# A change to a kernel

A Trainium2 kernel in Tile for eight cores. Each change is traced through the code before it is run; then its result is given, and at the end why.

## The reference

~~~python
import numpy as np
import jax
import jax.numpy as jnp
def _softmax(x, axis=-1):
    return jax.nn.softmax(x, axis=axis)
def _gelu(x):
    return jax.nn.gelu(x, approximate=True)
def _silu(x):
    return jax.nn.silu(x)
def _sigmoid(x):
    return jax.nn.sigmoid(x)
def _layernorm(x, axis=-1, eps=1e-05):
    m = jnp.mean(x, axis=axis, keepdims=True)
    v = jnp.var(x, axis=axis, keepdims=True)
    return (x - m) / jnp.sqrt(v + eps)
def _scatter_add(tgt, idx, src, axis=0):
    return tgt.at[idx].add(src)
def _segment_sum(src, seg, n):
    return jax.ops.segment_sum(src, seg, n)
kernel_name = 'mk_macaron_d1_jaxref_r8_ae141d'
def setup_float32(seed: int=0):
    np.random.seed(seed)
    _w = jnp.asarray
    def _L0_attn_setup():
        import jax, jax.numpy as jnp
        import numpy as np
        B, T, D, H, R = (4, 512, 128, 16, 32)
        DH = D // H
        key = jax.random.key(0)
        ks = jax.random.split(key, 5)
        s = 0.02
        return {'x': jax.random.normal(ks[0], (B, T, D), dtype=jnp.float32), 'Wq': jax.random.normal(ks[1], (D, D), dtype=jnp.float32) * s, 'bq': jnp.zeros((D,), dtype=jnp.float32), 'Wd': jax.random.normal(ks[2], (D, R), dtype=jnp.float32) * s, 'bd': jnp.zeros((R,), dtype=jnp.float32), 'Wu': jax.random.normal(ks[3], (R, 2 * D), dtype=jnp.float32) * s, 'bu': jnp.zeros((2 * D,), dtype=jnp.float32), 'Wo': jax.random.normal(ks[4], (D, D), dtype=jnp.float32) * s, 'bo': jnp.zeros((D,), dtype=jnp.float32)}
    _L0_attn_in = _L0_attn_setup()
    def _L0_ffn_setup():
        import jax, jax.numpy as jnp
        import numpy as np
        D_MODEL = 128
        D_FF = 512
        NUM_EXPERTS = 8
        TOP_K = 2
        BATCH = 4
        SEQ = 256
        key = jax.random.key(0)
        ks = jax.random.split(key, 8)
        s = 0.02
        x = jax.random.normal(ks[0], (BATCH, SEQ, D_MODEL), dtype=jnp.float32)
        router_w = jax.random.normal(ks[1], (D_MODEL, NUM_EXPERTS), dtype=jnp.float32) * s
        router_b = jnp.zeros((NUM_EXPERTS,), dtype=jnp.float32)
        W1 = jax.random.normal(ks[2], (NUM_EXPERTS, D_MODEL, D_FF), dtype=jnp.float32) * s
        b1 = jnp.zeros((NUM_EXPERTS, D_FF), dtype=jnp.float32)
        W2 = jax.random.normal(ks[3], (NUM_EXPERTS, D_FF, D_MODEL), dtype=jnp.float32) * s
        b2 = jnp.zeros((NUM_EXPERTS, D_MODEL), dtype=jnp.float32)
        return {'x': x, 'router_w': router_w, 'router_b': router_b, 'W1': W1, 'b1': b1, 'W2': W2, 'b2': b2}
    _L0_ffn_in = _L0_ffn_setup()
    _d = {'L0_attn_x': _L0_attn_in['x'], 'L0_attn_Wq': _L0_attn_in['Wq'], 'L0_attn_bq': _L0_attn_in['bq'], 'L0_attn_Wd': _L0_attn_in['Wd'], 'L0_attn_bd': _L0_attn_in['bd'], 'L0_attn_Wu': _L0_attn_in['Wu'], 'L0_attn_bu': _L0_attn_in['bu'], 'L0_attn_Wo': _L0_attn_in['Wo'], 'L0_attn_bo': _L0_attn_in['bo'], 'L0_ffn_router_w': _L0_ffn_in['router_w'], 'L0_ffn_router_b': _L0_ffn_in['router_b'], 'L0_ffn_W1': _L0_ffn_in['W1'], 'L0_ffn_b1': _L0_ffn_in['b1'], 'L0_ffn_W2': _L0_ffn_in['W2'], 'L0_ffn_b2': _L0_ffn_in['b2']}
    _x0 = _d['L0_attn_x']
    _d['L0_attn_x'] = jax.random.normal(jax.random.fold_in(jax.random.key(0), 1), (16, 256, 128), dtype=_x0.dtype)
    del _x0
    return _d
def reference_float32(L0_attn_x, L0_attn_Wq, L0_attn_bq, L0_attn_Wd, L0_attn_bd, L0_attn_Wu, L0_attn_bu, L0_attn_Wo, L0_attn_bo, L0_ffn_router_w, L0_ffn_router_b, L0_ffn_W1, L0_ffn_b1, L0_ffn_W2, L0_ffn_b2):
    def _L0_attn_ref(x, Wq, bq, Wd, bd, Wu, bu, Wo, bo):
        import jax, jax.numpy as jnp
        import numpy as np
        B, T, D, H, R = (4, 512, 128, 16, 32)
        DH = D // H
        b, t = (x.shape[0], x.shape[1])
        q = (x @ Wq + bq).reshape(b, t, H, DH)
        kv = ((x @ Wd + bd) @ Wu + bu).reshape(b, t, H, 2 * DH)
        k, v = (kv[..., :DH], kv[..., DH:])
        q = jax.nn.elu(q) + 1.0
        k = jax.nn.elu(k) + 1.0
        context = jnp.einsum('bthd,bthe->bhde', k, v)
        out = jnp.einsum('bthd,bhde->bthe', q, context)
        k_sum = k.sum(axis=1)
        z = 1.0 / (jnp.einsum('bthd,bhd->bth', q, k_sum) + 1e-06)
        out = out * z[..., None]
        return out.reshape(b, t, D) @ Wo + bo
    def _L0_ffn_ref(x, router_w, router_b, W1, b1, W2, b2):
        import jax, jax.numpy as jnp
        import numpy as np
        D_MODEL = 128
        D_FF = 512
        NUM_EXPERTS = 8
        TOP_K = 2
        BATCH = 4
        SEQ = 256
        logits = jnp.einsum('bsd,de->bse', x, router_w) + router_b
        topk_scores, topk_idx = jax.lax.top_k(logits, TOP_K)
        topk_gates = jax.nn.softmax(topk_scores, axis=-1)
        onehot = jax.nn.one_hot(topk_idx, NUM_EXPERTS, dtype=x.dtype)
        combine = jnp.einsum('bsk,bske->bse', topk_gates, onehot)
        combine_e = jnp.moveaxis(combine, -1, 0)
        def expert_step(acc, params):
            w1, bb1, w2, bb2, c = params
            h = jax.nn.relu(jnp.einsum('bsd,df->bsf', x, w1) + bb1)
            y = jnp.einsum('bsf,fd->bsd', h, w2) + bb2
            return (acc + y * c[..., None], None)
        out, _ = jax.lax.scan(expert_step, jnp.zeros_like(x), (W1, b1, W2, b2, combine_e))
        return out
    x = L0_attn_x
    x = x + 0.5 * _L0_ffn_ref(_layernorm(x, axis=-1), L0_ffn_router_w, L0_ffn_router_b, L0_ffn_W1, L0_ffn_b1, L0_ffn_W2, L0_ffn_b2)
    x = x + _L0_attn_ref(_layernorm(x, axis=-1), L0_attn_Wq, L0_attn_bq, L0_attn_Wd, L0_attn_bd, L0_attn_Wu, L0_attn_bu, L0_attn_Wo, L0_attn_bo)
    x = x + 0.5 * _L0_ffn_ref(_layernorm(x, axis=-1), L0_ffn_router_w, L0_ffn_router_b, L0_ffn_W1, L0_ffn_b1, L0_ffn_W2, L0_ffn_b2)
    return x
_drawn_inputs = setup_float32
def setup_float32(seed=0):
    import zlib
    import numpy as np
    out = dict(_drawn_inputs(seed))
    spreads = {'L0_attn_bq': (0.0, 2.0),
     'L0_attn_bd': (0.0, 0.8),
     'L0_attn_bu': (0.0, 0.314),
     'L0_attn_bo': (0.0, 0.1),
     'L0_ffn_router_b': (0.0, 0.1),
     'L0_ffn_b1': (0.0, 0.372),
     'L0_ffn_b2': (0.0, 0.1)}
    factors = {'L0_attn_Wq': 22.752, 'L0_attn_Wd': 8.0, 'L0_attn_Wu': 8.0}
    for name, (base, spread) in spreads.items():
        noise = np.random.default_rng([zlib.crc32(name.encode()), seed]).standard_normal(out[name].shape)
        drawn = base * np.exp(spread * noise) if base else spread * noise
        out[name] = jnp.asarray(drawn.astype(out[name].dtype))
    for name, factor in factors.items():
        out[name] = (out[name] * factor).astype(out[name].dtype)
    return out
def setup_inputs():
    return {k: jnp.asarray(v).astype(jnp.bfloat16) for k, v in setup_float32(0).items()}
def reference(**inputs):
    out = reference_float32(**{k: v.astype(jnp.float32) for k, v in inputs.items()})
    return jax.tree.map(lambda v: v.astype(jnp.bfloat16), out)
~~~

## The kernel

This version passes the check below.

~~~python
import re
import ml_dtypes
import numpy as np
import concourse.tile as tile
from concourse import bass, mybir
from concourse.libnrt import (
    PhysicalAddress,
    get_dma_mask_from_physical,
    logical_to_physical_core_id,
)
N_CORES = 8
BF = mybir.dt.bfloat16
F32 = mybir.dt.float32
ACTF = mybir.ActivationFunctionType
ALU = mybir.AluOpType
AX = mybir.AxisListType
E = 8
D = 128
FF = 512
H = 16
NB = 2
TJ = 2
R = 32
N_WARM = 6
EULER = float(np.float32(np.e))
POOL_FOLD = (6, 7)
N_DVE = {"a0": 4, "a1": 2, "c0": 3, "c1": 5}
ORDER = """
    0D 1D 2D 3D 9D 4A 7D 14P0 5A 6A 8P1 10P 15D 16P2 11A 12P3 1W4 17D 13A 47P1
    28P3 49P0 48D 18P2 50A 56P4 54P5 30D 115D 20P6 19A 29D 51P1 35D 117D 114D 52P 21A 31D 34D
    64P0 123D 62P2 32D 55A 57D 24P3 75P6 33A 65A 22P7 63D 73P5 58P4 23A 37D 59P 76D 26G 66P2
    74A 67P 38D 83P7 36D 25A 39D 46D 81P6 116D 40D 77P5 118A 41D 84A 98P3 42D 43G 121D 27G
    89P0 53D 119A 78P 82A 60D 122P7 124P 91P1 79D 120A 99A 44P4 85P6 61G 125D 45D 86P 92A 68D
    126P3 106P7 127D 90A 70P4 128D 69G 88D 160P2 71D 166P1 161A 100P0 133D 129D 132D 72G 87D 146P4 93P5
    101A 130D 107D 94P 144P6 108P2 131A 80G 167A 135D 150P0 95D 102P7 96D 147A 109A 103P 136D 145D 97G
    148P5 137D 185P4 134D 151A 138D 110P2 139D 111P 186A 105D 141G 168P0 140D 104D 149A 152P6 113D 193P4 169A
    112D 158P7 219D 179P5 153A 217G 218D 142P0 221D 229P2 220D 180D 187P1 222A 154P6 223A 155P 188A 224D 177P5
    226D 159A 170P3 143D 225P1 156D 227P 171P 178A 162P7 228D 157G 172D 194A 163P 230P 232P5 164D 181P3 233A
    231P4 236A 195P1 165G 235D 234A 209P7 237D 196A 174P6 239P4 238D 182P 173G 175A 240D 189P2 241D 210A 242P5
    183D 190P 176G 244A 197P4 191D 201P3 245A 243P5 198P 184G 202A 249D 203P2 246D 250P7 199D 204A 247P3 192G
    211P5 2W6 251D 248D 212A 253D 205P7 252D 200G 206P 255D 254D 213P3 259D 256A 214P 261D 257A 208D 258A
    260P5 207D 262P 7W2 216D 263A 215D 316P7 351D 349G 350D 264P3 291P5 317A 266D 284P2 353D 265D 352D 292D
    282P4 354A 318P6 285A 341P7 267D 268D 355A 289P5 270D 319A 356D 333P2 358D 324P1 269A 290A 271D 357P6 273D
    359P 272D 361P0 274D 335P3 334A 360D 275D 293P5 276D 283A 362P 336D 364P6 294P 365A 363P2 480G 277D 286P4
    368A 367D 287P 366A 279G 481G 369D 297P3 325A 278D 370D 371P2 310P0 298A 482G 372D 337P1 288D 374P6 373D
    483G 338P 311D 376A 308P4 299P2 484G 377A 295D 375P6 320P3 300A 378D 321P 296G 381D 343P5 309A 342D 379P2
    382P6 326P0 485G 344A 383D 301P4 380D 280P7 327A 385D 486G 302P 384D 345P2 281A 387D 386D 346P 393D 388A
    391D 328P0 322D 389A 329P 390A 303D 392P7 394P 305P5 312P3 330D 395A 304G 313P 331D 306A 396P7 429P4 398D
    449P5 397D 403D 307G 430A 399D 447P0 402D 400D 314D 421P6 401A 448A 423P7 450D 315G 416P3 422A 414P4 405D
    404D 431P0 406D 424A 323G 407D 441P5 408D 456P6 432A 409D 425P7 410D 411G 415D 332G 426P 442A 433P0 427D
    417A 434P 412P5 340D 439P4 435D 413A 418P3 440A 348D 419P 339D 437P0 458P5 457A 420D 443P4 438D 459A 444P
    428G 347D 451P6 445D 452P 446D 472P2 436G 453D 464P5 473A 454D 466P4 465D 474P0 455G 467A 461P6 460P2 475A
    469P5 463D 462D 477P4 471D 468P6 476P2 479D 470D 478D
"""
def input_shard_spec():
    return {"L0_attn_x": (("core_a", "core_b", "hbm"), None, None)}
PE, ACT, DVE, POOL = "pe", "act", "dve", "pool"
def _lat(a, b):
    if a is None:
        return 0
    if a == b:
        return 0 if a == PE else 127
    return 195 if PE in (a, b) else 140
class _Op:
    __slots__ = ("opts", "fn", "deps", "prio", "take", "free", "end", "eng", "at", "bank")
    def __init__(self, opts, fn, deps, prio, take, free, at):
        self.opts, self.fn, self.deps, self.prio = opts, fn, deps, prio
        self.take, self.free, self.at = take, free, at
        self.end = self.eng = None
class _Plan:
    def __init__(self, slots):
        self.ops = []
        self.slots = slots
    def add(self, opts, fn, deps=(), prio=0, take=None, free=None, at=0):
        op = _Op([opts] if isinstance(opts, tuple) else opts, fn, [d for d in deps if d is not None], prio, take, free or [], at)
        self.ops.append(op)
        return op
    def order(self):
        engines = {"P": PE, "A": ACT, "D": DVE, "G": POOL}
        out = []
        for t in ORDER.split():
            i, eng, bank = re.fullmatch(r"(\d+)([A-Z])(\d?)", t).groups()
            if eng == "W":
                out.append((int(i), int(bank)))
                continue
            op = self.ops[int(i)]
            op.eng = engines[eng]
            op.bank = int(bank) if bank else None
            out.append(op)
        return out
def _consts():
    ident = np.eye(128, dtype=np.float32)
    fold = np.eye(128, dtype=np.float32)
    fold[127, :] = -1.0
    fold[:, 127] = 0.0
    iota = np.tile(np.arange(8, dtype=np.float32), (128, 4))
    mask = np.kron(np.eye(16, dtype=np.float32), np.ones((8, 8), np.float32))
    bf = ml_dtypes.bfloat16
    return np.concatenate([ident, fold, iota], axis=1).astype(bf), mask.astype(bf)
def kernel(tc: tile.TileContext, ins: dict, outs: list) -> None:
    nc = tc.nc
    out = outs[0]
    x = ins["L0_attn_x"]
    W1, b1 = ins["L0_ffn_W1"], ins["L0_ffn_b1"]
    W2, b2 = ins["L0_ffn_W2"], ins["L0_ffn_b2"]
    pools = []
    def pool(name, bufs, **kw):
        p = tc.tile_pool(name=name, bufs=bufs, **kw)
        pools.append(p)
        return p.__enter__()
    cst = pool("cst", 1)
    hp = pool("hp", 24)
    tp = pool("tp", 16)
    banks = [pool(f"bank{i}", 1, space=bass.MemoryType.PSUM) for i in range(8)]
    nc.scalar.preload_act_table_set("natural_log_exp_and_others")
    warm = cst.tile([128, 512], BF, name="warm")
    nc.vector.memset(warm[:], 0.0)
    eps_ln = cst.tile([128, 1], F32, name="eps_ln")
    eps_z = cst.tile([128, 1], F32, name="eps_z")
    nc.vector.memset(eps_ln[:], 1e-5)
    nc.vector.memset(eps_z[:], 1e-6 * EULER)
    pw = banks[7].tile([128, 512], F32, name="warm_ps", tag="ps")
    for _ in range(N_WARM):
        nc.tensor.matmul(pw[:], lhsT=warm[:, 0:128], rhs=warm[:], start=True, stop=True)
    xin = [cst.tile([128, TJ, D], BF, name=f"xin{b}") for b in range(NB)]
    ctab = cst.tile([128, 2 * 128 + 32], BF, name="ctab")
    maskt = cst.tile([128, 128], BF, name="maskt")
    w1raw = [cst.tile([128, 2, FF], BF, name=f"w1raw{i}") for i in range(4)]
    w1f = cst.tile([128, E, FF], BF, name="w1f")
    w2 = [cst.tile([128, 2, 4, D], BF, name=f"w2_{i}") for i in range(4)]
    rwr = cst.tile([128, E], BF, name="rwr")
    rwf = cst.tile([128, E], BF, name="rwf")
    b2s = cst.tile([E, D], BF, name="b2s")
    b2h = cst.tile([128, D], BF, name="b2h")
    wqr = cst.tile([128, D], BF, name="wqr")
    wqf = cst.tile([128, D], BF, name="wqf")
    wdr = cst.tile([128, 128], BF, name="wdr")
    wdT = cst.tile([128, 128], BF, name="wdT")
    wur = cst.tile([128, 2 * D], BF, name="wur")
    wkv = cst.tile([128, 2, D], BF, name="wkv")
    wor = cst.tile([128, D], BF, name="wor")
    bob = cst.tile([128, D], BF, name="bob")
    c1, c2 = _consts()
    cd1 = nc.inline_tensor(c1, name="ctab_const")
    cd2 = nc.inline_tensor(c2, name="mask_const")
    def row(ap):
        return ap.rearrange("(o n) -> o n", o=1)
    def load_x(b):
        nc.sync.dma_start(out=xin[b][:], in_=x[b].rearrange("(p j) d -> p j d", j=TJ))
    def load_w1(i):
        nc.sync.dma_start(out=w1raw[i][:], in_=W1[2 * i : 2 * i + 2].rearrange("e k f -> k e f"))
    def load_w2(i):
        nc.sync.dma_start(
            out=w2[i][:], in_=W2[2 * i : 2 * i + 2].rearrange("e (p c) d -> p e c d", c=4)
        )
    load_x(0)
    nc.scalar.dma_start(out=ctab[:], in_=cd1[:])
    nc.sync.dma_start(out=w1raw[0][:, 0, :], in_=W1[0])
    nc.scalar.dma_start(out=w1raw[0][:, 1, :], in_=W1[1])
    load_w2(0)
    load_w1(1)
    load_x(1)
    nc.sync.dma_start(out=b2s[:], in_=b2[:])
    load_w2(1)
    load_w1(2)
    load_w1(3)
    brow = {}
    for e in POOL_FOLD:
        brow[e] = cst.tile([128, FF], BF, name=f"brow{e}")
        nc.sync.dma_start(out=brow[e][:], in_=W1[e, 127:128, :].broadcast_to([128, FF]))
    load_w2(2)
    load_w2(3)
    nc.gpsimd.dma_start(out=rwr[:], in_=ins["L0_ffn_router_w"][:])
    nc.gpsimd.dma_start(out=rwf[127:128, :], in_=row(ins["L0_ffn_router_b"][:]))
    nc.gpsimd.dma_start(out=w1f[127:128, :, :].rearrange("o e f -> o (e f)"), in_=row(b1[:].rearrange("e f -> (e f)")))
    xh = {}
    for key in ("a0", "a1", "b0", "b1", "c0", "c1"):
        xh[key] = cst.tile([128, TJ, D], BF, name=f"xh_{key}")
        if key[0] == "b":
            nc.gpsimd.memset(xh[key][:, :, 127:128], 1.0)
    one = cst.tile([128, TJ, D], BF, name="one")
    avg = cst.tile([128, 128], BF, name="avg")
    nc.gpsimd.memset(one[:], 1.0)
    rest = EULER
    for lo, hi in ((0, 64), (64, 96), (96, 128)):
        part = float(np.float32(np.array(rest / (hi - lo)).astype(ml_dtypes.bfloat16)))
        nc.gpsimd.memset(avg[lo:hi, :], part)
        rest -= part * (hi - lo)
    cbz = {}
    for key in ("a0", "a1", "c0", "c1"):
        cbz[key] = cst.tile([128, TJ, 128], BF, name=f"cb_{key}")
        nc.gpsimd.memset(cbz[key][:], 0.0)
    nc.gpsimd.memset(b2h[:], 0.0)
    vt = []
    for b in range(NB):
        vt.append(cst.tile([128, TJ, D + 1], BF, name=f"vt{b}"))
        nc.gpsimd.memset(vt[b][:, :, 128:129], 1.0)
    nc.gpsimd.memset(wdr[:, R:128], 0.0)
    nc.gpsimd.memset(wdT[:], 0.0)
    nc.gpsimd.memset(wur[:], 0.0)
    nc.gpsimd.memset(wdT[R : R + 1, 127:128], 1.0)
    nc.sync.dma_start(out=wdr[:, 0:R], in_=ins["L0_attn_Wd"][:])
    nc.gpsimd.dma_start(out=wdT[0:R, 127:128], in_=ins["L0_attn_bd"][:].rearrange("(n o) -> n o", o=1))
    nc.sync.dma_start(out=wur[0:R, :], in_=ins["L0_attn_Wu"][:])
    nc.gpsimd.dma_start(out=wur[R : R + 1, :], in_=row(ins["L0_attn_bu"][:]))
    nc.sync.dma_start(out=wqr[:], in_=ins["L0_attn_Wq"][:])
    nc.gpsimd.dma_start(out=wqf[127:128, :], in_=row(ins["L0_attn_bq"][:]))
    nc.sync.dma_start(out=maskt[:], in_=cd2[:])
    nc.sync.dma_start(out=wor[:], in_=ins["L0_attn_Wo"][:])
    nc.sync.dma_start(out=bob[:], in_=row(ins["L0_attn_bo"][:]).broadcast_to([128, D]))
    every = cst.tile([128, NB, N_CORES, TJ * D], BF, name="every")
    ident = ctab[:, 0:128]
    fold = ctab[:, 128:256]
    iota = ctab[:, 256:288]
    mask = maskt[:]
    plan = _Plan({"h": 3, "y": 3, "m": 2})
    T = {}
    W2_AT = [4460, 4460, 6290, 6290, 9480, 9480, 10280, 10280]
    def new(key, p, shape, dt, **kw):
        T[key] = p.tile(shape, dt, name="_".join(str(k) for k in key), **kw)
        return T[key]
    now = {}
    def psum(shape, dt=F32):
        b = now["bank"]
        ps = T.pop(("filled", b), None)
        return banks[b].tile(shape, dt, name="ps", tag="ps") if ps is None else ps
    def bank():
        return psum([128, 512])
    def psmall(key, shape, dt):
        T[key] = psum(shape, dt)
        return T[key]
    def filler(n, b):
        ps = banks[b].tile([128, 512], F32, name="ps", tag="ps")
        for _ in range(n):
            nc.tensor.matmul(ps[:, 0:128], lhsT=warm[:, 0:128], rhs=warm[:, 0:128], start=True, stop=True)
        T["filled", b] = ps
    def copy(eng, out_, in_):
        if eng == ACT:
            nc.scalar.copy(out=out_, in_=in_)
        else:
            nc.vector.tensor_copy(out=out_, in_=in_)
    def mm(n):
        return int(n * 0.516)
    fold_ops = {}
    def fold_w1(e, prio, at):
        if e in POOL_FOLD:
            fold_ops[e] = plan.add(
                (POOL, 1105),
                lambda _: nc.gpsimd.tensor_tensor(
                    out=w1f[0:127, e, :], in0=w1raw[e // 2][0:127, e % 2, :], in1=brow[e][0:127, :], op=ALU.subtract
                ), prio=prio, at=at,
            )
            return
        def f1(_):
            ps = T["fw", e] = bank()
            nc.tensor.matmul(ps[:], lhsT=fold, rhs=w1raw[e // 2][:, e % 2, :], start=True, stop=True)
        m = plan.add((PE, mm(512)), f1, prio=prio, take=("h", ("fw", e)), at=at)
        fold_ops[e] = plan.add(
            [(ACT, 478), (DVE, 598)],
            lambda eng: copy(eng, w1f[0:127, e, :], T["fw", e][0:127, :]),
            [m], prio, free=[("fw", e)],
        )
    def small_fold(key, n, emit, evac, cost, prio, at, deps=()):
        m = plan.add((PE, mm(n)), emit, deps, prio, take=("m", (key,)), at=at)
        return plan.add([(ACT, cost), (DVE, cost + 20)], evac, [m], prio, free=[(key,)])
    def fold_router(prio, at):
        def f(_):
            ps = psmall(("fr",), [128, E], F32)
            nc.tensor.matmul(ps[:], lhsT=fold, rhs=rwr[:], start=True, stop=True)
        return small_fold("fr", 128, f, lambda eng: copy(eng, rwf[0:127, :], T[("fr",)][0:127, :]), 100, prio, at)
    def fold_attn(prio, at):
        def f1(_):
            ps = psmall(("fq",), [128, 128], F32)
            nc.tensor.matmul(ps[:], lhsT=fold, rhs=wqr[:], start=True, stop=True)
        def f2(_):
            ps = psmall(("fd",), [128, 128], F32)
            nc.tensor.matmul(ps[:], lhsT=wdr[:], rhs=fold, start=True, stop=True)
        def f3(_):
            ps = psmall(("fkv",), [128, 256], F32)
            nc.tensor.matmul(ps[:], lhsT=wdT[:], rhs=wur[:], start=True, stop=True)
        a = small_fold("fq", 128, f1, lambda eng: copy(eng, wqf[0:127, :], T[("fq",)][0:127, :]), 180, prio, at)
        b = small_fold("fd", 128, f2, lambda eng: copy(eng, wdT[0:R, 0:127], T[("fd",)][0:R, 0:127]), 180, prio, at)
        def kv_evac(eng):
            w = T[("fkv",)][:].rearrange("p (h t d) -> p t h d", h=H, t=2)
            for t in range(2):
                dst_, src_, scale = wkv[:, t, :].rearrange("p (h d) -> p h d", h=H), w[:, t], (EULER, 1.0)[t]
                if eng == ACT:
                    nc.scalar.activation(out=dst_, in_=src_, func=ACTF.Copy, scale=scale)
                else:
                    nc.vector.tensor_scalar(out=dst_, in0=src_, scalar1=scale, scalar2=None, op0=ALU.mult)
        c = small_fold("fkv", 256, f3, kv_evac, 380, prio, at, [b])
        return [a, c]
    def ln_tiles(u):
        for n, shape in (("st", [128, TJ, 6]), ("mv", [128, TJ, 2]), ("lnv", [128, TJ, 1]), ("rstd", [128, TJ, 1])):
            T[n, u] = cst.tile(shape, F32, name=f"{n}{u}")
        T["xT", u] = cst.tile([128, TJ * 128], BF, name=f"xT{u}")
    def layernorm(u, js, src, sdeps, prio, at=0):
        if ("st", u) not in T:
            ln_tiles(u)
        st, mv, lnv, rstd, xT = (T[n, u] for n in ("st", "mv", "lnv", "rstd", "xT"))
        t = xh[u]
        lo, hi = js[0], js[-1] + 1
        scaled = u[0] == "b"
        sts = [
            plan.add((DVE, 202), lambda _, j=j: nc.vector.bn_stats(out=st[:, j, :], in_=src()[:, j, :]), [sdeps[j]], prio, at=at)
            for j in js
        ]
        ag = [
            plan.add((DVE, 75), lambda _, j=j: nc.vector.bn_aggr(out=mv[:, j, :], in_=st[:, j, :]), [o], prio)
            for j, o in zip(js, sts)
        ]
        a = plan.add(
            (ACT, 188),
            lambda _: nc.scalar.activation(out=lnv[:, lo:hi, :], in_=mv[:, lo:hi, 1:2], func=ACTF.Ln, bias=eps_ln[:]),
            ag, prio,
        )
        if not scaled:
            ones = plan.add(
                (ACT, 95),
                lambda _: nc.scalar.activation(out=t[:, lo:hi, 127:128], in_=lnv[:, lo:hi, :], func=ACTF.Exp, scale=0.5),
                [a], prio,
            )
        a = plan.add(
            (ACT, 95),
            lambda _: nc.scalar.activation(out=rstd[:, lo:hi, :], in_=lnv[:, lo:hi, :], func=ACTF.Exp, scale=-0.5), [a], prio,
        )
        T["rstd_op", u] = a
        tr = []
        key = ("pt", u, lo)
        def trans(j):
            if j == lo:
                psmall(key, [128, len(js) * 128], BF)
            nc.tensor.transpose(T[key][:, (j - lo) * 128 : (j - lo + 1) * 128], t[:, j, :], ident)
        for j in js:
            if scaled:
                ap = [plan.add(
                    (DVE, 256),
                    lambda _, j=j: nc.vector.tensor_scalar(
                        out=t[:, j, 0:127], in0=src()[:, j, 0:127], scalar1=mv[:, j, 0:1], scalar2=rstd[:, j, :],
                        op0=ALU.subtract, op1=ALU.mult,
                    ), [a], prio,
                )]
            else:
                ap = [ones, plan.add(
                    (DVE, 162 if u[0] == "a" else 198),
                    lambda _, j=j: nc.vector.tensor_scalar(
                        out=t[:, j, 0:127], in0=src()[:, j, 0:127], scalar1=mv[:, j, 0:1], scalar2=None, op0=ALU.subtract,
                    ), [ag[j - lo]], prio,
                )]
            tr.append(plan.add((PE, mm(128)), lambda _, j=j: trans(j), ap + tr, prio, take=("m", key) if j == lo else None))
        n = len(js)
        return plan.add(
            [(DVE, 65 + 67 * n), (ACT, 55 + 105 * n)],
            lambda eng: copy(eng, xT[:, lo * 128 : hi * 128], T[key][:]), tr, prio, free=[key],
        )
    def route(u, src, x_op, extra, prio):
        xT = T["xT", u]
        def t_(n, shape, dt=F32):
            return cst.tile(shape, dt, name=f"{n}{u}")
        mx = t_("mx", [128, TJ, 8])
        ix = t_("ix", [128, TJ, 8], mybir.dt.uint32)
        d, ex, den = t_("gd", [128, TJ, 1]), t_("gex", [128, TJ, 1]), t_("gden", [128, TJ, 1])
        g = t_("gg", [128, TJ, 2])
        oh, c, cs = t_("oh", [128, TJ, 2, E]), t_("c", [128, TJ, E]), t_("cs", [128, TJ, E])
        rstd = T["rstd", u]
        cb, cT = cbz[u], t_("cT", [128, TJ * 128], BF)
        acc = t_("acc", [128, TJ, D])
        T["c", u], T["acc", u] = cs, acc
        V = nc.vector
        def logits(_):
            ps = psmall(("pr", u), [128, TJ, E], F32)
            for j in range(TJ):
                nc.tensor.matmul(ps[:, j, :], lhsT=xT[:, j * 128 : (j + 1) * 128], rhs=rwf[:], start=True, stop=True)
        o = plan.add((PE, 20), logits, [*x_op, extra], prio, take=("m", ("pr", u)))
        mo = [
            plan.add((DVE, 77), lambda _, j=j: V.max(out=mx[:, j, :], in_=T["pr", u][:, j, :]), [o], prio, free=[("pr", u)])
            for j in range(TJ)
        ]
        od = plan.add(
            (DVE, 71), lambda _: V.tensor_tensor(out=d[:], in0=mx[:, :, 1:2], in1=mx[:, :, 0:1], op=ALU.subtract), mo, prio
        )
        od = plan.add(
            (DVE, 71), lambda _: V.tensor_tensor(out=d[:], in0=d[:], in1=rstd[:], op=ALU.mult), [od, T["rstd_op", u]], prio
        )
        oe = plan.add((ACT, 95), lambda _: nc.scalar.activation(out=ex[:], in_=d[:], func=ACTF.Exp), [od], prio)
        io = [
            plan.add(
                (DVE, 77),
                lambda _, j=j: V.max_index(out=ix[:, j, :], in_max=mx[:, j, :], in_values=T["pr", u][:, j, :]), [mo[j]], prio,
                free=[("pr", u)],
            )
            for j in range(TJ)
        ]
        o1 = plan.add(
            (DVE, 102),
            lambda _: V.tensor_tensor(
                out=oh[:], in0=iota.rearrange("p (j k e) -> p j k e", j=TJ, k=2),
                in1=ix[:, :, 0:2].unsqueeze(3).broadcast_to([128, TJ, 2, E]), op=ALU.is_equal,
            ), io, prio,
        )
        o2 = plan.add(
            (DVE, 70), lambda _: V.tensor_scalar(out=den[:], in0=ex[:], scalar1=1.0, scalar2=None, op0=ALU.add), [oe], prio
        )
        o2 = plan.add((DVE, 81), lambda _: V.reciprocal(out=g[:, :, 0:1], in_=den[:]), [o2], prio)
        o2 = plan.add(
            (DVE, 71), lambda _: V.tensor_tensor(out=g[:, :, 1:2], in0=g[:, :, 0:1], in1=ex[:], op=ALU.mult), [o2], prio
        )
        o2 = plan.add(
            (DVE, 102),
            lambda _: V.tensor_tensor(
                out=oh[:], in0=oh[:], in1=g[:].unsqueeze(3).broadcast_to([128, TJ, 2, E]), op=ALU.mult
            ), [o1, o2], prio,
        )
        oc = plan.add(
            (DVE, 85), lambda _: V.tensor_tensor(out=c[:], in0=oh[:, :, 0, :], in1=oh[:, :, 1, :], op=ALU.add), [o2], prio
        )
        o_c = plan.add(
            (DVE, 85), lambda _: V.tensor_tensor(out=cs[:], in0=c[:], in1=rstd[:].broadcast_to([128, TJ, E]), op=ALU.mult),
            [oc], prio,
        )
        prio += 300
        o = plan.add((POOL, 136), lambda _: nc.gpsimd.tensor_copy(out=cb[:, :, 0:E], in_=c[:]), [oc], prio)
        def tr(_):
            ps = psmall(("pc", u), [128, TJ * 128], BF)
            for j in range(TJ):
                nc.tensor.transpose(ps[:, j * 128 : (j + 1) * 128], cb[:, j, :], ident)
        o = plan.add((PE, 132), tr, [o], prio, take=("m", ("pc", u)))
        o = plan.add([(DVE, 198), (ACT, 264)], lambda eng: copy(eng, cT[:], T["pc", u][:]), [o], prio, free=[("pc", u)])
        T["cT", u] = cT
        return o_c, o
    def ffn(u, src, x_op, route_ops, prio, folds=None, dst=None):
        xT, c, acc = T["xT", u], T["c", u], T["acc", u]
        prev = [None] * TJ
        early = N_DVE[u] > 2
        first = 1 if early else 0
        if early:
            accd = cst.tile([128, TJ, D], F32, name=f"accd{u}")
            prevd = [None] * TJ
        for e in range(E):
            pr = prio + 10 * e
            wv = w1f[:, e, :].rearrange("k (p c) -> k c p", c=4)
            def up(s, e=e, wv=wv):
                ph = T["ph", u, e, s] = bank()[:].rearrange("p (f t) -> p f t", f=2)
                for f in range(2):
                    nc.tensor.matmul(ph[:, f, :], lhsT=wv[:, 2 * s + f, :], rhs=xT[:], start=True, stop=True)
            M = 3 if u == "c1" else 2
            split = u == "c1" and e >= E - 3
            def y_(j, e=e, split=split):
                return T["py", u, e, j][:] if split else T["py", u, e][:, j, :]
            def relu(eng, s, e=e):
                if ("h", u, e) not in T:
                    T["h", u, e] = hp.tile([128, 4, TJ * 128], BF, name="h")
                dst_ = T["h", u, e][:, 2 * s : 2 * s + 2, :]
                src_ = T["ph", u, e, s]
                if eng == ACT:
                    nc.scalar.activation(out=dst_, in_=src_, func=ACTF.Relu, scale=0.5)
                else:
                    nc.vector.tensor_scalar(out=dst_, in0=src_, scalar1=0.0, scalar2=0.5, op0=ALU.max, op1=ALU.mult)
            def down(j, e=e, split=split, y_=y_):
                if split:
                    T["py", u, e, j] = psum([128, D])
                elif j == 0:
                    T["py", u, e] = psum([128, TJ, D])
                py, h = y_(j), T["h", u, e]
                for f in range(4):
                    nc.tensor.matmul(
                        py, lhsT=h[:, f, j * 128 : (j + 1) * 128], rhs=w2[e // 2][:, e % 2, f, :],
                        start=f == 0, stop=f == 3,
                    )
            def comb(j, e=e, y_=y_, M=M):
                d_ = dst if (dst is not None and e == E - 1) else acc
                i_ = acc
                if e < E - M:
                    d_, i_ = accd, src() if e == E - N_DVE[u] and u != "c1" else accd
                nc.vector.scalar_tensor_tensor(
                    out=d_[:, j, :], in0=y_(j, e), scalar=c[:, j, e : e + 1],
                    in1=i_[:, j, :], op0=ALU.mult, op1=ALU.add,
                )
            def gate(e=e):
                t = T["t", u, e] = tp.tile([128, TJ, D], F32, name="t")
                nc.vector.tensor_tensor(
                    out=t[:], in0=T["py", u, e][:], in1=c[:, :, e : e + 1].broadcast_to([128, TJ, D]), op=ALU.mult
                )
            def add(e=e):
                in1 = acc
                if e == first:
                    in1 = T["t", u, 0] if early else src()
                nc.gpsimd.tensor_tensor(out=acc[:], in0=T["t", u, e][:], in1=in1[:], op=ALU.add)
            def b2mm(_):
                ps = psmall(("pb", u), [128, TJ, D], F32)
                for j in range(TJ):
                    nc.tensor.matmul(
                        ps[:, j, :], lhsT=T["cT", u][:, j * 128 : (j + 1) * 128], rhs=b2h[:], start=True, stop=True
                    )
            def b2add(_):
                nc.vector.tensor_tensor(out=accd[:], in0=T["pb", u][:], in1=src()[:], op=ALU.add)
            def b2ev(eng):
                t = T["t", u, "b2"] = tp.tile([128, TJ, D], F32, name="t")
                copy(eng, t[:], T["pb", u][:])
            ev = []
            for s in range(2):
                o = plan.add(
                    (PE, mm(512)), lambda _, s=s, up=up: up(s), [x_op, folds[e] if folds else None], pr,
                    take=("h", ("ph", u, e, s)),
                )
                ev.append(
                    plan.add(
                        [(ACT, 478), (DVE, 598)], lambda eng, s=s, relu=relu: relu(eng, s), [o], pr,
                        free=[("ph", u, e, s)],
                    )
                )
            y = []
            for j in range(TJ):
                y.append(
                    plan.add(
                        (PE, mm(512)), lambda _, j=j, down=down: down(j), ev + ([] if split else y), pr - 5,
                        take=("y", ("py", u, e, j) if split else ("py", u, e)) if j == 0 or split else None, at=W2_AT[e],
                    )
                )
            if E - N_DVE[u] <= e < E - M:
                prevd = [
                    plan.add(
                        (DVE, 263), lambda _, j=j, comb=comb: comb(j), y + [prevd[j], route_ops[0]], pr, free=[("py", u, e)]
                    )
                    for j in range(TJ)
                ]
                if e == E - M - 1:
                    o = plan.add(
                        (POOL, 679),
                        lambda _: nc.gpsimd.tensor_tensor(out=acc[:], in0=acc[:], in1=accd[:], op=ALU.add),
                        prevd + [prev[0]], pr,
                    )
                    prev = [o] * TJ
            elif e >= E - M:
                prev = [
                    plan.add(
                        (DVE, 263), lambda _, j=j, comb=comb: comb(j), ([y[j]] if split else y) + [prev[j], route_ops[0]], pr,
                        free=[("py", u, e, j) if split else ("py", u, e)]
                    )
                    for j in range(TJ)
                ]
            else:
                o = plan.add((DVE, 335), lambda _, g=gate: g(), y + [route_ops[0]], pr, free=[("py", u, e)])
                if e >= first:
                    o = plan.add((POOL, 679), lambda _, a=add: a(), [o, prev[0]], pr)
                prev = [o] * TJ
                if e == 2:
                    o = plan.add((PE, 132), b2mm, [route_ops[1]], pr, take=("m", ("pb", u)))
                    if u == "c1":
                        o = plan.add((DVE, 335), b2add, [o, x_op], pr, free=[("pb", u)])
                        prevd = [o] * TJ
                    else:
                        o = plan.add([(ACT, 264), (DVE, 331)], b2ev, [o], pr, free=[("pb", u)])
                        o = plan.add((POOL, 679), lambda _, a=add: a("b2"), [o, prev[0]], pr)
                        prev = [o] * TJ
        return prev
    def attn(b, src, sdeps, folds, prio):
        u = f"b{b}"
        V = nc.vector
        def t_(n, shape, dt=F32):
            return cst.tile(shape, dt, name=f"{n}{u}")
        x1b = t_("x1b", [128, TJ, D])
        obo = plan.add(
            (POOL, 679),
            lambda _: nc.gpsimd.tensor_tensor(
                out=x1b[:], in0=src()[:], in1=bob[:].unsqueeze(1).broadcast_to([128, TJ, D]), op=ALU.add
            ), sdeps, prio + 500,
        )
        ox = layernorm(u, [0, 1], src, sdeps, prio)
        xT = T["xT", u]
        ek, k = t_("ek", [128, TJ, D], BF), t_("kk", [128, TJ, D], BF)
        eq, q = t_("eq", [128, TJ * 128], BF), t_("qq", [128, TJ * 128], BF)
        kd = t_("kd", [128, 2, D], BF)
        z, o_ = t_("z", [128, TJ * 128]), t_("o", [128, TJ * 128], BF)
        x2 = t_("x2", [128, TJ, D])
        def k_one(_):
            ps = psmall(("pk", u), [128, TJ, D], F32)
            nc.tensor.matmul(ps[:], lhsT=avg[:], rhs=one[:], start=True, stop=False)
        def km(_):
            for j in range(TJ):
                nc.tensor.matmul(
                    T["pk", u][:, j, :], lhsT=xT[:, j * 128 : (j + 1) * 128], rhs=wkv[:, 0, :], start=False, stop=j == TJ - 1
                )
        def vm(_):
            ps = psmall(("pv", u), [128, TJ, D], F32)
            for j in range(TJ):
                nc.tensor.matmul(
                    ps[:, j, :], lhsT=xT[:, j * 128 : (j + 1) * 128], rhs=wkv[:, 1, :], start=True, stop=True
                )
        def qm(_):
            ps = psmall(("pq", u), [128, TJ * 128], F32)
            nc.tensor.matmul(ps[:], lhsT=wqf[:], rhs=xT[:], start=True, stop=True)
        o = plan.add((PE, mm(256)), k_one, sdeps, prio, take=("m", ("pk", u)))
        okk = plan.add((PE, mm(256)), km, [ox, folds[1], o], prio)
        okv = plan.add((PE, mm(256)), vm, [ox, folds[1]], prio + 2, take=("m", ("pv", u)))
        oq = plan.add((PE, mm(256)), qm, [ox, folds[0]], prio, take=("m", ("pq", u)))
        oek = plan.add(
            (ACT, 264),
            lambda _: nc.scalar.activation(out=ek[:], in_=T["pk", u][:], func=ACTF.Exp, scale=1.0 / EULER), [okk], prio,
        )
        ov = plan.add(
            [(ACT, 264), (DVE, 331)], lambda eng: copy(eng, vt[b][:, :, 0:128], T["pv", u][:]), [okv], prio + 2,
            free=[("pv", u)],
        )
        ok = plan.add(
            (DVE, 335),
            lambda _: V.scalar_tensor_tensor(
                out=k[:], in0=ek[:], scalar=EULER, in1=T["pk", u][:], op0=ALU.min, op1=ALU.max
            ), [oek], prio, free=[("pk", u)],
        )
        oeq = plan.add((ACT, 264), lambda _: nc.scalar.activation(out=eq[:], in_=T["pq", u][:], func=ACTF.Exp), [oq], prio + 5)
        o = plan.add(
            (DVE, 135), lambda _: V.tensor_scalar(out=eq[:], in0=eq[:], scalar1=1.0, scalar2=None, op0=ALU.min), [oeq], prio + 5
        )
        oqq = plan.add(
            (DVE, 335),
            lambda _: V.scalar_tensor_tensor(out=q[:], in0=T["pq", u][:], scalar=0.0, in1=eq[:], op0=ALU.max, op1=ALU.add),
            [o], prio + 5, free=[("pq", u)],
        )
        def ctx(_):
            ps = psmall(("pctx", u), [128, D + 1], F32)
            for j in range(TJ):
                nc.tensor.matmul(ps[:], lhsT=k[:, j, :], rhs=vt[b][:, j, :], start=j == 0, stop=j == TJ - 1)
        oc = plan.add((PE, mm(258)), ctx, [ok, ov], prio, take=("m", ("pctx", u)))
        o1 = plan.add(
            (DVE, 163),
            lambda _: V.tensor_scalar(out=kd[:, 1, :], in0=mask, scalar1=T["pctx", u][:, 128:129], scalar2=None, op0=ALU.mult),
            [oc], prio, free=[("pctx", u)],
        )
        o2 = plan.add(
            (DVE, 202), lambda _: V.tensor_tensor(out=kd[:, 0, :], in0=T["pctx", u][:, 0:128], in1=mask, op=ALU.mult),
            [oc], prio, free=[("pctx", u)],
        )
        def den(_):
            ps = psmall(("pd", u), [128, TJ * 128], F32)
            nc.tensor.matmul(ps[:], lhsT=kd[:, 1, :], rhs=q[:], start=True, stop=True)
        def num(_):
            ps = psmall(("pn", u), [128, TJ * 128], F32)
            nc.tensor.matmul(ps[:], lhsT=kd[:, 0, :], rhs=q[:], start=True, stop=True)
        od = plan.add((PE, mm(256)), den, [o1, oqq], prio, take=("m", ("pd", u)))
        on = plan.add((PE, mm(256)), num, [o2, oqq], prio, take=("m", ("pn", u)))
        oz = plan.add(
            (ACT, 357),
            lambda _: nc.scalar.activation(out=z[:], in_=T["pd", u][:], func=ACTF.Ln, bias=eps_z[:]), [od], prio,
            free=[("pd", u)],
        )
        oz = plan.add((ACT, 305), lambda _: nc.scalar.activation(out=z[:], in_=z[:], func=ACTF.Exp, scale=-1.0), [oz], prio)
        res = []
        for j in range(TJ):
            cols = slice(j * 128, (j + 1) * 128)
            pr = prio + j
            o = plan.add(
                (DVE, 198),
                lambda _, cols=cols: V.tensor_tensor(out=o_[:, cols], in0=T["pn", u][:, cols], in1=z[:, cols], op=ALU.mult),
                [oz, on], pr, free=[("pn", u)],
            )
            def proj(_, j=j, cols=cols):
                ps = psmall(("po", u, j), [128, D], F32)
                nc.tensor.matmul(ps[:], lhsT=o_[:, cols], rhs=wor[:], start=True, stop=True)
            o = plan.add((PE, mm(128)), proj, [o], pr, take=("m", ("po", u, j)))
            res.append(
                plan.add(
                    (DVE, 198),
                    lambda _, j=j: V.tensor_tensor(out=x2[:, j, :], in0=T["po", u, j][:], in1=x1b[:, j, :], op=ALU.add),
                    [o, obo], pr, free=[("po", u, j)],
                )
            )
        T["x2", b] = x2
        return res
    ob = [cst.tile([128, TJ, D], BF, name=f"ob{b}") for b in range(NB)]
    W1_AT = [3210, 3670, 5250, 5250, 7080, 7080, 8290, 8700]
    CH = -250
    J = [0, 1]
    src = {
        "a0": lambda: xin[0], "a1": lambda: xin[1], "c0": lambda: T["x2", 0], "c1": lambda: T["x2", 1],
    }
    xa = layernorm("a0", J, src["a0"], [None, None], CH, at=2300)
    fr = fold_router(CH, 4100)
    for e in range(E):
        fold_w1(e, 10 * e - 12, W1_AT[e])
    ra = route("a0", src["a0"], [xa], fr, CH)
    plan.add(
        (DVE, 102), lambda _: nc.vector.tensor_scalar(out=b2h[0:E, :], in0=b2s[:], scalar1=0.5, scalar2=None, op0=ALU.mult),
        at=7300,
    )
    pa = ffn("a0", src["a0"], xa, ra, 0, folds=fold_ops)
    xb = layernorm("a1", J, src["a1"], [None, None], 45, at=5450)
    rb = route("a1", src["a1"], [xb], fr, 46)
    fa = fold_attn(70, 12500)
    pb = ffn("a1", src["a1"], xb, rb, 1000, folds=fold_ops)
    s2 = attn(0, lambda: T["acc", "a0"], pa, fa, CH)
    xa2 = layernorm("c0", J, src["c0"], s2, CH)
    ra2 = route("c0", src["c0"], [xa2], fr, CH)
    pa2 = ffn("c0", src["c0"], xa2, ra2, 2000, dst=ob[0])
    t2 = attn(1, lambda: T["acc", "a1"], pb, fa, CH)
    xb2 = layernorm("c1", J, src["c1"], t2, CH)
    rb2 = route("c1", src["c1"], [xb2], fr, CH)
    last = ffn("c1", src["c1"], xb2, rb2, 3000, dst=ob[1])
    o = None
    for r in range(1, N_CORES):
        o = plan.add(
            (POOL, 455 if r < N_CORES - 1 else 1490), lambda _, r=r: nc.gpsimd.memset(every[:, :, r, :], 0.0), [o],
            prio=5000, at=29500,
        )
    seq = plan.order()
    E_ = mybir.EngineType
    with tc.manual_schedule(engines={E_.PE, E_.Activation, E_.DVE, E_.Pool}):
        for op in seq:
            if isinstance(op, tuple):
                filler(*op)
            else:
                now["bank"] = op.bank
                op.fn(op.eng)
    with tc.collective(replica_groups=[list(range(N_CORES))], shared_outs=[every[:, b] for b in range(NB)], sems=NB + 1) as cc:
        for b in range(NB):
            pieces = [(0, [0, 1])]
            if b == NB - 1:
                pieces = [(b + n, [j]) for n, j in enumerate(sorted((0, 1), key=lambda j: seq.index(last[j]) if seq else j))]
            for arm in tc.SwitchCoreId([mybir.EngineType.Pool], n=256):
                rank = arm.logical % N_CORES
                me = arm.pa.phys
                root = logical_to_physical_core_id(arm.logical - rank, arm.node_id_4, trn_type="TRN2")
                if rank != 0:
                    pa = PhysicalAddress.from_phys(root, node_id=arm.node_id_4)
                    for sem, js in pieces:
                        lo, hi = js[0], js[-1] + 1
                        cc.remote_dma(
                            every[:, b, rank, lo * D : hi * D],
                            ob[b][:, lo:hi, :].rearrange("p j d -> p (j d)"),
                            remote_sem=cc.sems[sem],
                            pid=pa.pnc,
                            routing_id=pa.rid,
                            dma_engine_mask=get_dma_mask_from_physical(me, root),
                        )
                else:
                    if b == 0:
                        cc.wait_entry_barrier(synchronizes=[every[:, n] for n in range(NB)])
                    n = sum(
                        bin(
                            get_dma_mask_from_physical(
                                logical_to_physical_core_id(arm.logical + r, arm.node_id_4, trn_type="TRN2"), root
                            )
                        ).count("1")
                        for r in range(1, N_CORES)
                    )
                    for sem, _ in pieces:
                        cc.wait_inc(cc.sems[sem], n, acquire=[every[:, b]])
            ov = out[:].rearrange("(r b) (p j) d -> b p r (j d)", b=NB, j=TJ)[b]
            nc.sync.dma_start(out=ov[:, 0:1, :], in_=ob[b][:].rearrange("p j d -> p (j d)").unsqueeze(1))
            [nc.sync, nc.scalar][b].dma_start(out=ov[:, 1:, :], in_=every[:, b, 1:, :])
    for p in reversed(pools):
        p.__exit__(None, None, None)
~~~

## The check

Each version is built for the chip and then run in the instruction-level simulator with its race detector on. The run must end, and the outputs must be finite and agree with the reference within bounds. A version can fail by a data race, a semaphore race, a deadlock, NaN or inf, wrong values, a read of memory that it has not written, or a refusal by the build. The simulator fills memory that was never written with NaN and refuses most reads of bytes that still belong to an earlier tile. Tile gives a tile its slot at its first write; tiles of one tag take their slots in the order in which the code first writes them, while other ready work may be reordered; a deadlock over slots is found when the kernel is built. The race detector takes semaphore waits and drains, with what follows from them, as order. Queue order serves between TensorE's matmuls and transposes, except in the row-tile case below; on another engine it does not order a compute instruction's write after an earlier compute instruction's read, whatever the distance. It also counts as data races, when nothing orders them, two engines on one PSUM bank and 32-partition quadrant, reads included; two matmuls from different row tiles of one tiling mode into one bank and quadrant; and two Pool instructions in which different Q7 cores both read or both write the same 16 partitions, the cores being counted from each operand's start partition. A wait on an engine's compute instruction covers its earlier compute instructions. Most reads of SBUF or PSUM bytes last written under another tensor's name are refused, padding included.

## Change 1, to the kernel above

~~~diff
--- before.py
+++ after.py
@@ -26,31 +26,31 @@
 POOL_FOLD = (6, 7)
 N_DVE = {"a0": 4, "a1": 2, "c0": 3, "c1": 5}
 ORDER = """
-    0D 1D 2D 3D 9D 4A 7D 14P0 5A 6A 8P1 10P 15D 16P2 11A 12P3 1W4 17D 13A 47P1
-    28P3 49P0 48D 18P2 50A 56P4 54P5 30D 115D 20P6 19A 29D 51P1 35D 117D 114D 52P 21A 31D 34D
-    64P0 123D 62P2 32D 55A 57D 24P3 75P6 33A 65A 22P7 63D 73P5 58P4 23A 37D 59P 76D 26G 66P2
-    74A 67P 38D 83P7 36D 25A 39D 46D 81P6 116D 40D 77P5 118A 41D 84A 98P3 42D 43G 121D 27G
-    89P0 53D 119A 78P 82A 60D 122P7 124P 91P1 79D 120A 99A 44P4 85P6 61G 125D 45D 86P 92A 68D
-    126P3 106P7 127D 90A 70P4 128D 69G 88D 160P2 71D 166P1 161A 100P0 133D 129D 132D 72G 87D 146P4 93P5
-    101A 130D 107D 94P 144P6 108P2 131A 80G 167A 135D 150P0 95D 102P7 96D 147A 109A 103P 136D 145D 97G
-    148P5 137D 185P4 134D 151A 138D 110P2 139D 111P 186A 105D 141G 168P0 140D 104D 149A 152P6 113D 193P4 169A
-    112D 158P7 219D 179P5 153A 217G 218D 142P0 221D 229P2 220D 180D 187P1 222A 154P6 223A 155P 188A 224D 177P5
-    226D 159A 170P3 143D 225P1 156D 227P 171P 178A 162P7 228D 157G 172D 194A 163P 230P 232P5 164D 181P3 233A
-    231P4 236A 195P1 165G 235D 234A 209P7 237D 196A 174P6 239P4 238D 182P 173G 175A 240D 189P2 241D 210A 242P5
-    183D 190P 176G 244A 197P4 191D 201P3 245A 243P5 198P 184G 202A 249D 203P2 246D 250P7 199D 204A 247P3 192G
-    211P5 2W6 251D 248D 212A 253D 205P7 252D 200G 206P 255D 254D 213P3 259D 256A 214P 261D 257A 208D 258A
-    260P5 207D 262P 7W2 216D 263A 215D 316P7 351D 349G 350D 264P3 291P5 317A 266D 284P2 353D 265D 352D 292D
-    282P4 354A 318P6 285A 341P7 267D 268D 355A 289P5 270D 319A 356D 333P2 358D 324P1 269A 290A 271D 357P6 273D
-    359P 272D 361P0 274D 335P3 334A 360D 275D 293P5 276D 283A 362P 336D 364P6 294P 365A 363P2 480G 277D 286P4
-    368A 367D 287P 366A 279G 481G 369D 297P3 325A 278D 370D 371P2 310P0 298A 482G 372D 337P1 288D 374P6 373D
-    483G 338P 311D 376A 308P4 299P2 484G 377A 295D 375P6 320P3 300A 378D 321P 296G 381D 343P5 309A 342D 379P2
-    382P6 326P0 485G 344A 383D 301P4 380D 280P7 327A 385D 486G 302P 384D 345P2 281A 387D 386D 346P 393D 388A
-    391D 328P0 322D 389A 329P 390A 303D 392P7 394P 305P5 312P3 330D 395A 304G 313P 331D 306A 396P7 429P4 398D
-    449P5 397D 403D 307G 430A 399D 447P0 402D 400D 314D 421P6 401A 448A 423P7 450D 315G 416P3 422A 414P4 405D
-    404D 431P0 406D 424A 323G 407D 441P5 408D 456P6 432A 409D 425P7 410D 411G 415D 332G 426P 442A 433P0 427D
-    417A 434P 412P5 340D 439P4 435D 413A 418P3 440A 348D 419P 339D 437P0 458P5 457A 420D 443P4 438D 459A 444P
-    428G 347D 451P6 445D 452P 446D 472P2 436G 453D 464P5 473A 454D 466P4 465D 474P0 455G 467A 461P6 460P2 475A
-    469P5 463D 462D 477P4 471D 468P6 476P2 479D 470D 478D
+    1D 0D 3D 2D 9D 4A 7D 14P0 5A 6A 8P1 10P 15D 16P2 11A 12P3 1W4 17D 13A 47P1
+    28P3 49P0 48D 18P2 50A 20P4 56P5 114D 54P6 19A 30D 21D 51P1 52P 55A 64P0 29D 115D 62P2 57A
+    31D 35D 24P4 34D 32D 75P6 65D 33A 22P3 63A 73P5 117D 58P7 37D 23A 76D 59P 26G 66P2 74A
+    67P 38D 36D 123D 81P3 25A 39D 116D 83P6 40D 121D 77P5 27G 118A 41D 78P 84A 42D 53D 89P4
+    119A 98P0 79D 82A 122P1 124P 43G 60D 91P6 120A 99A 44P5 125D 85P3 61G 45D 86P 92A 68D 126P0
+    150P1 128D 90A 70P5 127D 69G 88D 179P2 133D 108P6 71D 151A 93P4 129D 87D 72G 109A 146P7 94P 132D
+    130D 100P1 131A 96D 147A 152P0 80G 135D 101A 95D 106P6 136D 166P7 134D 137D 144P4 107D 160P3 167A 97G
+    102P1 103P 138D 161A 145D 148P6 139D 110P7 104D 141G 153A 111P 140D 105D 168P3 149A 112D 185P4 113D 169A
+    154P1 218D 158P6 217G 219D 180A 155P 220D 221D 187P3 222A 156D 170P7 223A 177P2 46D 188A 157G 226D 142P1
+    209P0 224D 159A 171P 178D 225P3 210A 227P 229P5 162P6 228D 163P 186A 172D 230P 232P3 164D 231P0 233A 181P7
+    143D 236A 195P4 165G 235D 234A 174P6 193P1 237D 196A 239P0 238D 189P5 173G 175A 240D 190P 241D 194A 242P3
+    182P 191D 176G 244A 201P0 183D 243P1 197P5 245A 198P 184G 202A 249D 203P7 246D 250P3 199D 204A 247P0 192G
+    211P1 2W6 251D 248D 212A 253D 205P3 252D 200G 206P 255D 254D 261D 213P0 256A 259D 214P 257A 208D 258A
+    260P1 207D 262P 7W7 216D 263A 215D 316P3 351D 349G 350D 264P0 291P1 353D 317A 265D 318P7 352D 266D 361P5
+    267D 270D 354A 324P6 292D 319A 282P3 289P4 355A 268D 283A 284P2 356D 341P1 358D 269A 333P7 285A 271D 273D
+    357P3 272D 359P 274D 335P0 334A 360D 286P2 275D 336A 362P 276D 290D 364P3 287P 365A 363P7 480G 297P0 277D
+    368A 367D 293P4 366A 279G 481G 294P 369D 342A 278D 371P7 370D 337P5 482G 298A 372D 338P 288D 374P3 310P1
+    295D 483G 376A 320P2 373D 296G 308P0 311D 377A 375P3 299P7 309A 381D 484G 321P 378D 343P1 300A 325D 379P0
+    485G 382P3 326P4 344A 383D 301P7 486G 380D 280P6 327A 385D 302P 384D 345P0 281A 387D 386D 346P 393D 388A
+    328P4 391D 322D 389A 329P 390A 303D 392P6 394P 305P1 312P2 330D 395A 304G 313P 331D 306A 396P6 449P7 397D
+    429P1 398D 307G 450A 399D 423P4 402D 403D 400D 314D 421P3 401A 430A 431P6 405D 424D 315G 416P2 432A 414P7
+    406D 447P1 404D 422A 407D 323G 456P4 408D 433P6 448A 409D 415D 434P 411G 332G 441P3 417A 410D 425P1 435D
+    442A 426P 412P2 340D 439P7 427D 413A 418P6 440A 339D 419P 348D 437P1 458P2 457A 420D 443P7 438D 459A 444P
+    428G 347D 451P4 445D 452P 446D 472P0 436G 453D 464P2 473A 454D 466P7 465D 474P1 455G 467A 461P4 460P0 475A
+    469P2 463D 462D 477P7 471D 468P4 476P0 479D 470D 478D
 """
 def input_shard_spec():
     return {"L0_attn_x": (("core_a", "core_b", "hbm"), None, None)}
~~~

### Trace

1. The diff has one hunk, the `ORDER` string.
   - The op set is unchanged; positions, evacuation engines and PSUM bank digits change.
   - Touched: emission order on PE, ACT, DVE and Pool; banks 0 to 7 (tag `ps`, bufs 1); fillers `1W4 2W6 7W7` (before: `7W2`); slot order of `h` (24) and `t` (16).
   - No shape, DMA or semaphore line changes.

2. Op numbers follow the `plan.add` calls.
   - 0 to 11 layernorm a0; 12, 13 router fold; 14 to 27 W1 folds; 28 to 45 route a0; 46 the `b2h` scaling.
   - 47 to 113 ffn a0; 114 to 125 layernorm a1; 126 to 143 route a1; 144 to 149 attention folds; 150 to 216 ffn a1.
   - 217 to 251 attn 0; 252 to 348 the c0 stage; 349 to 383 attn 1; 384 to 479 the c1 stage; 480 to 486 memsets.
   - `order()` emits tokens as listed and never consults `deps`. Each producer must therefore stand before its consumer in the text.

3. First trips of the bank walk.
   - `14P0` is evacuated by `15D` before `49P0`. `8P1 10P` is read by `11A` before `47P1`.
   - `16P2` is read by `17D` before `18P2`. `12P3` is read by `13A` before `28P3`.
   - The logits in bank 3 are read by 30, 29, 35 and 34, all before `22P3`.
   - `1D 0D 3D 2D 9D` is legal: statistics and aggregates work per `j`, and op 9 needs only the j=1 mean.
   - Op 7 precedes `8P1`, and op 5 has written column 127 by then.

4. Do the fillers hand a wrong shape to the next tile? `psum` returns the popped [128, 512] F32 tile whatever shape is asked for.
   - After `1W4` the next user of bank 4 is `20P4`, a W1 fold through `bank()`.
   - After `2W6` it is `324P6`, an up matmul. After `7W7` it is `318P7`, also an up matmul.
   - All three ask for [128, 512] F32. The preceding readers, `175A` for bank 6 and `204A` for bank 7, stand before the fillers. Closed.

5. Middle trips, stage a0.
   - `51P1 52P` is read by `53D` before `122P1`. `58P7` is read by `60D` before `146P7`.
   - `66P2` is read by `68D` before `179P2`. `77P5` is read by `79D` before `44P5`, and that by `45D` before `70P5`.
   - `85P3 86P` is read by 88 and 87 before `160P3`. Gate 79 before gate 68 is harmless, since each has its own `t`.
   - Adds 61, 69, 72, 80 and 97 stand after their gates or combs. Banks close here.

6. Inputs of `70P5`: this is `b2mm` for a0, with `lhsT=T["cT", u][...]` and `rhs=b2h[:]`. `cT` is written by `45D`, earlier on the line before.
   Who writes `b2h`? First `nc.gpsimd.memset(b2h[:], 0.0)`, then op 46: `tensor_scalar(out=b2h[0:E, :], in0=b2s[:], scalar1=0.5, ...)`.
   - In the removed lines `46D` stands after `39D`, long before `70P4`.
   - In the added lines the fourth row reads `39D 116D 83P6 40D`, without it. The only `46D` is in `177P2 46D 188A`, four rows after `70P5`.
   - `146P7` is a different token.

7. Can anything make op 70 see the scaled bias anyway?
   - `b2mm` lists only `route_ops[1]` as a dep, and `order()` ignores deps.
   - Dependencies follow emission: op 70 reads after the Pool memset, and op 46 becomes a later write that must wait for that read.
   - The read is therefore ordered and initialised, and it returns zeros. It is neither a race nor NaN.
   - `71D` then copies `pb` = 0 into `t`, and `72G` adds zero to `acc`. Nothing adds `b2` for a0 later.
   - Ops 174, 305 and 437 stand after `46D`, so a1, c0 and c1 use the real bias.

8. Size of the loss. `L0_ffn_b2` is drawn with spread 0.1.
   - The missing term is 0.5 · Σ gate · b2. With two gates summing to 1 this is about 0.035 to 0.05 per element, for all 128·2 rows of batch 0 in every core.
   - The same FFN's other part is comparable: `W2` has scale 0.02 over 512 terms, so y is about 0.1 to 0.2 before the factor 0.5.
   - The residual is about unit size, so the omission is several percent, well above bf16 rounding.
   - It passes into the attention (k, v and the context sum) and the c0 router, where close top-2 choices can flip.
   - The bounds are not printed, so a pass within loose bounds remains possible.

9. Remaining banks, a1 and attn 0.
   - 150→151 before `100P1`; 152→153 before `209P0`; 179→180 before `177P2`; 148→149 before `158P6`.
   - 170→172 before `181P7`; 229/230→235 before `189P5`; 225/227→228 before `232P3`; 231→234 before `239P0`.
   - 203→204 before `7W7`; 205→208, 207 before `316P3`; 213→216, 215 before `264P0`.
   - `147A` writes `wdT` before `148P6`, and `149A` writes `wkv` before `230P`. These close.

10. Remaining banks, c0, attn 1 and c1.
   - 361/362→367 before `337P5`; 363→366 before `371P7`; 286→288 before `320P2`; 293→295 before `326P4`.
   - 324→325 before `280P6`; 345→348, 347 before `472P0`; 337→340, 339 before `458P5`.
   - Last trips: 451→453, 454 before `461P4`; 461→463 before `468P4`; 460→462 before `476P0`; 467 before `477P7`; 465 before `469P2`.
   - No reader of a bank stands after its next owner, so no slot cycle appears.
   - `h` has 32 tiles in 24 slots and `t` 21 in 16. The 25th and 17th first writes fall in c1 or just before it, long after the oldest tiles were consumed.

11. Same-bank engine conflicts: each bank has one tile at a time, and tracked accesses order PE against the evacuating engine. `361P5` opens an accumulation that `362P` continues, and no other first matmul lands in bank 5 between them.

12. Weighing. The one fault is certain on every schedule: `70P5` is emitted before `46D`, so `b2h` is still its zero memset and stage a0 loses its output bias. Banks, fillers and chains hold, so the build and run should finish with finite but wrong numbers in half of the rows.

Verdict before the run: it gives wrong values (chance of passing: 7 in 100).

### Result

The version gave wrong values.

~~~text
AssertionError: relative error 2.609508e-02 > 2e-2
assert 0.02609508459197559 < 0.02
~~~

## Trying a fix

Steps 6 and 7 found it: `70P5` is emitted before `46D`, so it multiplies `cT` by the zeros of the `b2h` memset and a0 loses its scaled `b2`. The message's relative error, 2.609508e-02 against 2e-2, fits step 8's loss of several percent in half of the rows. A repair must emit op 46 once, before `70P5`; its old neighbour `39D` serves.

~~~diff
--- before.py
+++ after.py
@@ -30,10 +30,10 @@
     28P3 49P0 48D 18P2 50A 20P4 56P5 114D 54P6 19A 30D 21D 51P1 52P 55A 64P0 29D 115D 62P2 57A
     31D 35D 24P4 34D 32D 75P6 65D 33A 22P3 63A 73P5 117D 58P7 37D 23A 76D 59P 26G 66P2 74A
-    67P 38D 36D 123D 81P3 25A 39D 116D 83P6 40D 121D 77P5 27G 118A 41D 78P 84A 42D 53D 89P4
+    67P 38D 36D 123D 81P3 25A 39D 46D 116D 83P6 40D 121D 77P5 27G 118A 41D 78P 84A 42D 53D 89P4
     119A 98P0 79D 82A 122P1 124P 43G 60D 91P6 120A 99A 44P5 125D 85P3 61G 45D 86P 92A 68D 126P0
     150P1 128D 90A 70P5 127D 69G 88D 179P2 133D 108P6 71D 151A 93P4 129D 87D 72G 109A 146P7 94P 132D
     130D 100P1 131A 96D 147A 152P0 80G 135D 101A 95D 106P6 136D 166P7 134D 137D 144P4 107D 160P3 167A 97G
     102P1 103P 138D 161A 145D 148P6 139D 110P7 104D 141G 153A 111P 140D 105D 168P3 149A 112D 185P4 113D 169A
-    154P1 218D 158P6 217G 219D 180A 155P 220D 221D 187P3 222A 156D 170P7 223A 177P2 46D 188A 157G 226D 142P1
+    154P1 218D 158P6 217G 219D 180A 155P 220D 221D 187P3 222A 156D 170P7 223A 177P2 188A 157G 226D 142P1
     209P0 224D 159A 171P 178D 225P3 210A 227P 229P5 162P6 228D 163P 186A 172D 230P 232P3 164D 231P0 233A 181P7
     143D 236A 195P4 165G 235D 234A 174P6 193P1 237D 196A 239P0 238D 189P5 173G 175A 240D 190P 241D 194A 242P3
~~~

With `46D` behind `39D`, the scaled bias is written before `70P5`, `174P6`, `305P1` and `437P1` read it. The op uses no PSUM bank and no rotating slot, and its inputs, the `b2s` load and the Pool memset, are issued in the prologue, so no wait cycle arises. The counts of ops stay the same. The other producer and consumer pairs recount in order; what remains is a second slip in `ORDER` hidden by this error. Chance of passing: 94 in 100.

The patched version passed the check.

The pass confirms that the misplaced token was the only fault the check could see. It shows nothing of how far the values stay inside the bound, and the patched version was not run on a chip. The patch cures the fault: `46D` now writes `b2h` before `70P5` reads it. It gives up only the late place of one DVE instruction, and the rest of the new order stays. One phrase before the run was loose: the only input of op 46 is `b2s`; the Pool memset is an earlier write of the same `b2h` rows.

## Why change 1 failed

The rule comes from the code together with Tile, which derives dependencies from the order in which accesses are emitted: a read gets the last writer emitted before it. `order()` ignores `deps`, and `b2mm` does not list op 46 there, so only the order string protected this pair. In the first kernel `46D` stood after `39D`, ahead of `70P4`. A chip would compute the same wrong values, since the program itself multiplies zeros (not run).

The trace in hindsight. Steps 6 and 7 decided it, and their argument holds but for the row count named below; the patched version, which moves only that token, confirms them.

Step 6, "four rows after `70P5`", is false: `70P5` is in the row beginning `150P1` and `46D` in the row beginning `154P1`, three rows later.

Step 10, "337→340, 339 before `458P5`", is false: `458P5` is the old token. The added string has `458P2`, and no tile takes bank 5 after `337P5`; the bank still closes.

Step 8 left the bounds open; the message settles them at 2e-2, exceeded. The bank and slot closures are borne out by the patched version.

To carry over. When a hand-written emission order is replaced, find for each operand of every op, moved or not, its last writer in the new text; a zeroing memset before the real producer turns a misplaced producer into silent zeros.
